# A change to a kernel

A Trainium2 kernel in Tile. Each change is traced through the code before it is run; then its result is given, and at the end why.

## The inputs

The reference program's inputs, by name, type and shape:

~~~text
L0_attn_hidden_states: float32 [2, 1024, 256]
L0_attn_Wqkv_w: float32 [4096, 256]
L0_attn_Wqkv_b: float32 [4096]
L0_attn_lambda_q1: float32 [128]
L0_attn_lambda_k1: float32 [128]
L0_attn_lambda_q2: float32 [128]
L0_attn_lambda_k2: float32 [128]
L0_attn_subln_w: float32 [256]
L0_attn_out_w: float32 [256, 2048]
L0_attn_out_b: float32 [256]
L0_ffn_W1: float32 [1024, 256]
L0_ffn_W2: float32 [256, 1024]
L0_ffn_W3: float32 [1024, 256]
L1_attn_Wq: float32 [256, 256]
L1_attn_bq: float32 [256]
L1_attn_Wk: float32 [256, 256]
L1_attn_bk: float32 [256]
L1_attn_Wv: float32 [256, 256]
L1_attn_bv: float32 [256]
L1_attn_Wo: float32 [256, 256]
L1_attn_bo: float32 [256]
L1_ffn_w12: float32 [8, 256, 256]
L1_ffn_w3: float32 [8, 256, 128]
L1_ffn_router_w: float32 [8, 256]
L1_ffn_expert_bias: float32 [8]
L1_ffn_sw1: float32 [1024, 256]
L1_ffn_sw2: float32 [1024, 256]
L1_ffn_sw3: float32 [256, 1024]
~~~

## The kernel

This version passes the check below.

~~~python
import math
from collections import deque
from contextlib import ExitStack
import concourse.bass as bass
import concourse.tile as tile
from concourse import mybir
from concourse.masks import make_identity
from concourse._compat import with_exitstack
F32 = mybir.dt.float32
AF = mybir.ActivationFunctionType
ALU = mybir.AluOpType
AX = mybir.AxisListType
PSUM = bass.MemoryType.PSUM
P = 128
B, S, D = 2, 1024, 256
NT = B * S
NCH = NT // P
NB = NT // 512
CB = S // P
EPS = 1e-5
NEG = -1.0e30
G = 4
HD = 128
LAMBDA_INIT = 0.8 - 0.6 * math.exp(-0.3 * 1)
QSCALE = HD ** -0.5
FF = 1024
NF = FF // P
NH, DH = 16, 16
NTL = 4
E = 8
@with_exitstack
def block_kernel(ctx: ExitStack, tc: tile.TileContext, t: dict, out: bass.AP):
    nc = tc.nc
    const = ctx.enter_context(tc.tile_pool(name="const", bufs=1))
    xpool = ctx.enter_context(tc.tile_pool(name="xpool", bufs=1))
    xtp = ctx.enter_context(tc.tile_pool(name="xtp", bufs=5))
    small = ctx.enter_context(tc.tile_pool(name="small", bufs=4))
    wf = ctx.enter_context(tc.tile_pool(name="wf", bufs=1))
    ps = ctx.enter_context(tc.tile_pool(name="ps", bufs=2, space=PSUM))
    def ps_wide(name):
        return ps.tile([P, 2, 512], F32, tag="s", name=name, bufs=2)
    def ps_bank(name):
        return ps.tile([P, 512], F32, tag="m", name=name, bufs=4)
    xs = []
    for c in range(NCH):
        xc = xpool.tile([P, D], F32, tag=f"x{c}", name=f"x{c}")
        nc.sync.dma_start(out=xc, in_=t["x"][c * P : (c + 1) * P, :])
        xs.append(xc)
    ident = const.tile([P, P], F32, tag="ident", name="ident")
    make_identity(nc, ident)
    mask_qk = const.tile([P, 2, P], F32, tag="mask_qk", name="mask_qk")
    nc.gpsimd.memset(mask_qk, 0.0)
    nc.gpsimd.affine_select(
        out=mask_qk, in_=mask_qk, compare_op=ALU.is_ge, fill=NEG, base=0,
        pattern=[[0, 2], [-1, P]], channel_multiplier=1,
    )
    mask_kq = const.tile([P, 2, P], F32, tag="mask_kq", name="mask_kq")
    nc.gpsimd.memset(mask_kq, 0.0)
    nc.gpsimd.affine_select(
        out=mask_kq, in_=mask_kq, compare_op=ALU.is_ge, fill=NEG, base=0,
        pattern=[[0, 2], [1, P]], channel_multiplier=-1,
    )
    neg_half = const.tile([P, 2], F32, tag="neg_half", name="neg_half")
    nc.gpsimd.memset(neg_half, -0.5)
    def load(pool, shape, src, name, tag=None, bufs=None):
        w = pool.tile(shape, F32, tag=tag or name, name=name, bufs=bufs)
        nc.sync.dma_start(out=w, in_=src)
        return w
    def rsqrt(dst, src, scale, n):
        nc.gpsimd.tensor_scalar(dst, src, scale, EPS, ALU.mult, ALU.add)
        nc.gpsimd.tensor_tensor(dst, dst, neg_half[:, :n], ALU.pow)
    def layernorm(xc, dst=None):
        st = small.tile([P, 6], F32, tag="ln_st", name="ln_st")
        nc.vector.bn_stats(st, xc)
        mv = small.tile([P, 2], F32, tag="ln_mv", name="ln_mv")
        nc.vector.bn_aggr(mv, st)
        rs = small.tile([P, 1], F32, tag="ln_rs", name="ln_rs")
        rsqrt(rs, mv[:, 1:2], 1.0, 1)
        nc.vector.tensor_scalar(
            xc if dst is None else dst, xc, mv[:, 0:1], rs, ALU.subtract, ALU.mult
        )
    def transposed(blk):
        xt = xtp.tile([P, 2, 512], F32, tag="xt", name=f"xt{blk}")
        for kc in range(2):
            pt = ps_bank("pxt")
            for c in range(4):
                nc.tensor.transpose(
                    pt[:, c * P : (c + 1) * P],
                    xs[blk * 4 + c][:, kc * P : (kc + 1) * P],
                    ident,
                )
            if kc == 0:
                nc.scalar.copy(xt[:, kc, :], pt)
            else:
                nc.vector.tensor_copy(xt[:, kc, :], pt)
        return xt
    def project(dst, w, cols, xt):
        for kc in range(2):
            nc.tensor.matmul(
                dst, lhsT=w[:, kc, cols], rhs=xt[:, kc, :], start=kc == 0, stop=kc == 1
            )
    l0 = ExitStack()
    wgp = l0.enter_context(tc.tile_pool(name="wgp", bufs=2))
    l0c = l0.enter_context(tc.tile_pool(name="l0c", bufs=1))
    qkv = l0.enter_context(tc.tile_pool(name="qkv", bufs=2))
    wk = l0.enter_context(tc.tile_pool(name="wk", bufs=2))
    def load_group(g):
        return load(wgp, [P, 2, 1024], t["wqkv"][g], f"wg{g}", tag="wg")
    wg_next = load_group(0)
    bqk = load(l0c, [P, 24], t["bqk"], "bqk")
    bv = load(l0c, [P, 1024], t["bv"].partition_broadcast(P), "bv")
    lam4 = load(l0c, [P, 4, HD], t["lam"].partition_broadcast(P), "lam4")
    outw = load(l0c, [P, 16, D], t["outw"].rearrange("(c p) n -> p c n", p=P), "outw")
    sub = load(l0c, [P, 2], t["subln"], "sub")
    outb = load(const, [P, D], t["outb"].partition_broadcast(P), "outb")
    w1 = load(wf, [P, 2, FF], t["w1"].rearrange("(k p) f -> p k f", p=P), "w1", tag="wa")
    w3 = load(wf, [P, 2, FF], t["w3"].rearrange("(k p) f -> p k f", p=P), "w3", tag="wb")
    had = load(l0c, [P, P], t["had"], "had")
    bqs = l0c.tile([P, 16], F32, tag="bqs", name="bqs")
    nc.vector.tensor_scalar(bqs, bqk[:, :16], QSCALE, None, ALU.mult)
    lprod = l0c.tile([P, 2, HD], F32, tag="lprod", name="lprod")
    nc.vector.tensor_tensor(lprod, lam4[:, 0:2, :], lam4[:, 2:4, :], ALU.mult)
    lsum = l0c.tile([P, 2], F32, tag="lsum", name="lsum")
    nc.vector.tensor_reduce(lsum, lprod, AX.X, ALU.add)
    lexp = l0c.tile([P, 2], F32, tag="lexp", name="lexp")
    nc.scalar.activation(lexp, lsum, AF.Exp)
    neglam = l0c.tile([P, 1], F32, tag="neglam", name="neglam")
    nc.vector.scalar_tensor_tensor(
        neglam, lexp[:, 1:2], LAMBDA_INIT, lexp[:, 0:1], ALU.subtract, ALU.subtract
    )
    outw_v = outw.rearrange("p (h e) n -> p h e n", e=2)
    for e in range(2):
        nc.gpsimd.tensor_scalar(
            outw_v[:, :, e, :], outw_v[:, :, e, :], sub[:, e : e + 1],
            1.0 - LAMBDA_INIT, ALU.mult, ALU.mult,
        )
    xts = [transposed(blk) for blk in range(NB)]
    for c in range(NCH):
        nc.gpsimd.tensor_tensor(xs[c], xs[c], outb, ALU.add)
    def hadamard_w2():
        raw = qkv.tile([P, NF, D], F32, tag="q", name="w2raw", bufs=3)
        nc.sync.dma_start(out=raw, in_=t["w2"].rearrange("(c p) n -> p c n", p=P))
        tmp = qkv.tile([P, NF, D], F32, tag="q", name="w2tmp", bufs=3)
        dst = wf.tile([P, NF, D], F32, tag="wc", name="w2h")
        for f2 in range(NF // 2):
            pw = ps_bank("pw2")
            for i in range(2):
                nc.tensor.matmul(
                    pw[:, i * D : (i + 1) * D], lhsT=had, rhs=raw[:, 2 * f2 + i, :],
                    start=True, stop=True,
                )
            nc.scalar.copy(
                tmp[:, 2 * f2 : 2 * f2 + 2, :].rearrange("p c n -> p (c n)"), pw
            )
        src, to = tmp, dst
        for h in (1, 2, 4):
            sv = src.rearrange("p (a two h) n -> p a two (h n)", two=2, h=h)
            tv = to.rearrange("p (a two h) n -> p a two (h n)", two=2, h=h)
            nc.gpsimd.tensor_tensor(tv[:, :, 0], sv[:, :, 0], sv[:, :, 1], ALU.add)
            nc.gpsimd.tensor_tensor(tv[:, :, 1], sv[:, :, 0], sv[:, :, 1], ALU.subtract)
            src, to = to, src
        return dst
    def l0_project(g, b, wg):
        qs = []
        for hh in range(2):
            q = qkv.tile([P, 2, S], F32, tag="q", name=f"q{g}{b}{hh}", bufs=3)
            for m in range(2):
                i = 2 * hh + m
                for n in range(2):
                    pq = ps_bank("pq")
                    project(pq, wg, bass.ts(i, P), xts[2 * b + n])
                    nc.scalar.activation(
                        q[:, m, n * 512 : (n + 1) * 512], pq, AF.Identity,
                        bias=bqs[:, 4 * g + i : 4 * g + i + 1], scale=QSCALE,
                    )
            qs.append(q)
        k = qkv.tile([P, 2, S], F32, tag="k", name=f"k{g}{b}")
        for m in range(2):
            for n in range(2):
                pk = ps_bank("pk")
                project(pk, wg, bass.ds(512 + m * P, P), xts[2 * b + n])
                j = 16 + 2 * g + m
                nc.vector.tensor_scalar(
                    k[:, m, n * 512 : (n + 1) * 512], pk, bqk[:, j : j + 1], None, ALU.add
                )
        v = qkv.tile([P, CB, D], F32, tag="v", name=f"v{g}{b}")
        for c in range(CB):
            pv = ps_bank("pv")
            xt = xts[2 * b + c // 4]
            for kc in range(2):
                nc.tensor.matmul(
                    pv[:, :D], lhsT=xt[:, kc, bass.ts(c % 4, P)],
                    rhs=wg[:, kc, 768:1024], start=kc == 0, stop=kc == 1,
                )
            nc.vector.tensor_tensor(
                v[:, c, :], pv[:, :D], bv[:, g * D : (g + 1) * D], ALU.add
            )
        return qs, k, v
    def l0_scores(q, k, qi, hh, r1):
        w = (qi + 1) * P
        es = []
        ssum = small.tile([P, 2], F32, tag="ssum", name="ssum")
        for m in range(2):
            sc = ps_wide("sc")
            scf = sc.rearrange("p a n -> p (a n)")
            for k0 in range(0, w, 512):
                k1 = min(k0 + 512, w)
                nc.tensor.matmul(
                    scf[:, k0:k1], lhsT=q[:, m, bass.ts(qi, P)], rhs=k[:, m, k0:k1],
                    start=True, stop=True,
                )
            nc.vector.tensor_tensor(
                scf[:, w - P : w], scf[:, w - P : w], mask_qk[:, 0, :], ALU.add
            )
            nm = small.tile([P, 1], F32, tag="nm", name="nm")
            nc.vector.tensor_reduce(nm, scf[:, :w], AX.X, ALU.max, negate=True)
            e = wk.tile([P, S], F32, tag=f"e{m}", name=f"e{m}")
            nc.scalar.activation(
                e[:, :w], scf[:, :w], AF.Exp, bias=nm, accum_out=ssum[:, m : m + 1]
            )
            es.append(e)
        rr = small.tile([P, 2], F32, tag="rr", name="rr")
        nc.vector.reciprocal(rr, ssum)
        cf = small.tile([P, 1], F32, tag="cf", name="cf")
        nc.vector.tensor_scalar(
            cf, ssum[:, 0:1], neglam, rr[:, 1:2], ALU.mult, ALU.mult
        )
        nc.vector.tensor_copy(r1[:, hh : hh + 1], rr[:, 0:1])
        nc.vector.scalar_tensor_tensor(
            es[0][:, :w], es[1][:, :w], cf, es[0][:, :w], ALU.mult, ALU.add
        )
        return es[0]
    def l0_values(p, v, qi, hh, po):
        pT = wk.tile([P, S], F32, tag="pT", name="pT")
        for k0 in range(0, qi + 1, 4):
            n = min(4, qi + 1 - k0)
            pt = ps_bank("ppt")
            for i in range(n):
                nc.tensor.transpose(pt[:, bass.ts(i, P)], p[:, bass.ts(k0 + i, P)], ident)
            if k0 == 0:
                nc.scalar.copy(pT[:, : n * P], pt[:, : n * P])
            else:
                nc.vector.tensor_copy(pT[:, k0 * P : (k0 + n) * P], pt[:, : n * P])
        for kc in range(qi + 1):
            nc.tensor.matmul(
                po[:, hh * D : (hh + 1) * D], lhsT=pT[:, bass.ts(kc, P)], rhs=v[:, kc, :],
                start=kc == 0, stop=kc == qi,
            )
    def l0_out(g, c, po, r1):
        ss = small.tile([P, 2], F32, tag="ss", name="ss")
        sq = wk.tile([P, D], F32, tag="sq", name="sq")
        for hh in range(2):
            nc.scalar.activation(
                sq, po[:, hh * D : (hh + 1) * D], AF.Square,
                scale=r1[:, hh : hh + 1], accum_out=ss[:, hh : hh + 1],
            )
        rs = small.tile([P, 2], F32, tag="rs", name="rs")
        rsqrt(rs, ss, 1.0 / D, 2)
        nc.gpsimd.tensor_tensor(rs, rs, r1, ALU.mult)
        on = wk.tile([P, 4, P], F32, tag="on", name="on")
        for hh in range(2):
            nc.vector.tensor_scalar(
                on[:, 2 * hh : 2 * hh + 2, :].rearrange("p c n -> p (c n)"),
                po[:, hh * D : (hh + 1) * D], rs[:, hh : hh + 1], None, ALU.mult,
            )
        pt = ps_bank("pot")
        for i in range(4):
            nc.tensor.transpose(pt[:, bass.ts(i, P)], on[:, i, :], ident)
        oT = wk.tile([P, 4, P], F32, tag="oT", name="oT")
        nc.scalar.copy(oT.rearrange("p c n -> p (c n)"), pt)
        py = ps_bank("py")
        for i in range(4):
            nc.tensor.matmul(
                py[:, :D], lhsT=oT[:, i, :], rhs=outw[:, 4 * g + i, :],
                start=i == 0, stop=i == 3,
            )
        nc.vector.tensor_tensor(xs[c], xs[c], py[:, :D], ALU.add)
        if g == G - 1:
            layernorm(xs[c])
    values, outs = deque(), deque()
    w2h = None
    for g in range(G):
        wg = wg_next
        if g + 1 < G:
            wg_next = load_group(g + 1)
        for b in range(B):
            if g == 1 and b == 0:
                w2h = hadamard_w2()
            qs, k, v = l0_project(g, b, wg)
            for qi in range(CB):
                r1 = small.tile([P, 2], F32, tag="r1", name="r1")
                hold = {}
                for hh in range(2):
                    p = l0_scores(qs[hh], k, qi, hh, r1)
                    if values:
                        values.popleft()()
                    if outs and hh == 1:
                        outs.popleft()()
                    def step(p=p, v=v, qi=qi, hh=hh, hold=hold, g=g, b=b, r1=r1):
                        if hh == 0:
                            hold["po"] = ps_bank("po")
                        l0_values(p, v, qi, hh, hold["po"])
                        if hh == 1:
                            outs.append(lambda: l0_out(g, b * CB + qi, hold["po"], r1))
                    values.append(step)
    while values:
        values.popleft()()
    while outs:
        outs.popleft()()
    l0.close()
    wl = ctx.enter_context(tc.tile_pool(name="wl", bufs=1))
    wq = load(wl, [P, 2, 512], t["wq"].rearrange("(k p) f -> p k f", p=P), "wq")
    wkk = load(wl, [P, 2, 512], t["wk"].rearrange("(k p) f -> p k f", p=P), "wkk")
    wv = load(wl, [P, 2, D], t["wv"].rearrange("(k p) f -> p k f", p=P), "wv")
    wo = load(wl, [P, 2, D], t["wo"].rearrange("(k p) f -> p k f", p=P), "wo")
    bq1 = load(wl, [P, NTL], t["bq1"], "bq1")
    bk1 = load(wl, [P, NTL], t["bk1"], "bk1")
    slope = load(wl, [P, NTL], t["slope"], "slope")
    bv1 = load(wl, [P, D], t["bv1"].partition_broadcast(P), "bv1")
    bo1 = load(wl, [P, D], t["bo1"].partition_broadcast(P), "bo1")
    w12 = load(wl, [P, 2, E * D], t["w12"].rearrange("(k p) f -> p k f", p=P), "w12")
    we3 = load(wl, [P, E, D], t["we3"].rearrange("(e p) n -> p e n", p=P), "we3")
    wr = load(wl, [P, 2, E], t["wr"].rearrange("(k p) e -> p k e", p=P), "wr")
    be = load(wl, [P, E], t["be"].partition_broadcast(P), "be")
    def gated(hp, wp, tag, n, wa, cols_a, wb, cols_b, xt):
        hT = hp.tile([P, n, 512], F32, tag=tag, name=tag)
        for f in range(n):
            pg = ps_wide("pg")
            project(pg[:, 0, :], wa, cols_a(f), xt)
            project(pg[:, 1, :], wb, cols_b(f), xt)
            sg = wp.tile([P, 512], F32, tag="sg", name="sg")
            nc.scalar.activation(sg, pg[:, 0, :], AF.Sigmoid)
            nc.vector.tensor_tensor(sg, sg, pg[:, 0, :], ALU.mult)
            nc.vector.tensor_tensor(hT[:, f, :], sg, pg[:, 1, :], ALU.mult)
        return hT
    with tc.tile_pool(name="h0p", bufs=2) as hp, tc.tile_pool(name="f0p", bufs=3) as wp:
        def f0_down(blk, hT):
            for c in range(4):
                po = ps_bank("pd")
                for f in range(NF):
                    nc.tensor.matmul(
                        po[:, :D], lhsT=hT[:, f, bass.ts(c, P)], rhs=w2h[:, f, :],
                        start=f == 0, stop=f == NF - 1,
                    )
                xc = xs[4 * blk + c]
                nc.vector.tensor_tensor(xc, xc, po[:, :D], ALU.add)
                layernorm(xc)
        prev = None
        for blk in range(NB):
            xt = transposed(blk)
            hT = gated(
                hp, wp, "h", NF, w1, lambda f: bass.ts(f, P), w3, lambda f: bass.ts(f, P), xt
            )
            if prev is not None:
                f0_down(*prev)
            prev = (blk, hT)
        f0_down(*prev)
    sw1 = load(wf, [P, 2, FF], t["sw1"].rearrange("(k p) f -> p k f", p=P), "sw1", tag="wa")
    sw2 = load(wf, [P, 2, FF], t["sw2"].rearrange("(k p) f -> p k f", p=P), "sw2", tag="wb")
    sw3 = load(wf, [P, NF, D], t["sw3"].rearrange("(c p) n -> p c n", p=P), "sw3", tag="wc")
    with ExitStack() as l1:
        l1c = l1.enter_context(tc.tile_pool(name="l1c", bufs=1))
        qk1 = l1.enter_context(tc.tile_pool(name="qk1", bufs=3))
        w1p = l1.enter_context(tc.tile_pool(name="w1p", bufs=2))
        pos = l1c.tile([P, S], F32, tag="pos", name="pos")
        nc.gpsimd.iota(
            pos, pattern=[[1, S]], base=-(S - 1), channel_multiplier=0,
            allow_small_or_imprecise_dtypes=True,
        )
        va = l1c.tile([P, CB, NH, 32], F32, tag="va", name="va")
        nc.gpsimd.memset(va, 0.0)
        nc.gpsimd.memset(va[:, :, :, DH : DH + 1], 1.0)
        mps = []
        for i in range(2):
            mp = l1c.tile([P, CB, 4, 32], F32, tag=f"mp{i}", name=f"mp{i}")
            nc.gpsimd.memset(mp, 0.0)
            mps.append(mp)
        def l1_project(b, tl, xt2):
            q = qk1.tile([P, S], F32, tag="q1", name=f"q1_{b}{tl}")
            k = qk1.tile([P, S], F32, tag="k1", name=f"k1_{b}{tl}")
            al = w1p.tile([P, S], F32, tag="al", name="al")
            nc.vector.tensor_scalar(
                al, pos, slope[:, tl : tl + 1], bk1[:, tl : tl + 1], ALU.mult, ALU.add
            )
            for n in range(2):
                cols = slice(n * 512, (n + 1) * 512)
                pq = ps_bank("pq1")
                project(pq, wq, bass.ts(tl, P), xt2[n])
                nc.vector.tensor_scalar(
                    q[:, cols], pq, bq1[:, tl : tl + 1], DH ** -0.5, ALU.add, ALU.mult
                )
                pk = ps_bank("pk1")
                project(pk, wkk, bass.ts(tl, P), xt2[n])
                nc.vector.tensor_tensor(k[:, cols], al[:, cols], pk, ALU.add)
            return q, k
        def l1_maxima(q, k, mp):
            for half in range(2):
                for qi in range(4 * half, 4 * half + 4):
                    w = (qi + 1) * P
                    parts = []
                    for jp in range(2):
                        dst = mp[:, qi, 2 * jp : 2 * jp + 2, DH + 1 : DH + 2]
                        for k0 in range(0, w, 512):
                            k1 = min(k0 + 512, w)
                            sc = ps_wide("sm")
                            for jj in range(2):
                                r = slice(32 * (2 * jp + jj), 32 * (2 * jp + jj) + 32)
                                nc.tensor.matmul(
                                    sc[:, jj, : k1 - k0], lhsT=q[r, bass.ts(qi, P)],
                                    rhs=k[r, k0:k1], start=True, stop=True,
                                )
                            if k1 == w:
                                d = sc[:, :, k1 - k0 - P : k1 - k0]
                                nc.vector.tensor_tensor(d, d, mask_qk, ALU.add)
                            if w <= 512:
                                to = dst
                            else:
                                to = small.tile([P, 2, 1], F32, tag=f"mx{k0}", name="mx")
                                parts.append(to)
                            nc.vector.tensor_reduce(
                                to, sc[:, :, : k1 - k0], AX.X, ALU.max, negate=True
                            )
                        if w > 512:
                            nc.vector.tensor_tensor(dst, parts[-2], parts[-1], ALU.min)
                pm = ps_bank("pm")
                for i in range(4):
                    nc.tensor.transpose(
                        pm[:, bass.ts(i, P)],
                        mp[:, 4 * half + i, :, :].rearrange("p j e -> p (j e)"), ident,
                    )
                cols = slice(half * 512, (half + 1) * 512)
                nc.vector.tensor_tensor(q[:, cols], q[:, cols], pm, ALU.add)
        def l1_attend(tl, q, k, osb):
            for qb in range(2):
                po = ps_bank("po1")
                nk = 4 * qb + 4
                late = deque()
                for kc in range(nk):
                    q0 = max(kc * P, qb * 512)
                    w = (qb + 1) * 512 - q0
                    for jp in range(2):
                        sc = ps_wide("sk")
                        for jj in range(2):
                            r = slice(32 * (2 * jp + jj), 32 * (2 * jp + jj) + 32)
                            nc.tensor.matmul(
                                sc[:, jj, :w], lhsT=k[r, bass.ts(kc, P)],
                                rhs=q[r, q0 : q0 + w], start=True, stop=True,
                            )
                        if kc >= 4 * qb:
                            nc.vector.tensor_tensor(
                                sc[:, :, :P], sc[:, :, :P], mask_kq, ALU.add
                            )
                        pe = w1p.tile([P, 2, 512], F32, tag="pe", name="pe", bufs=3)
                        nc.scalar.activation(pe[:, :, :w], sc[:, :, :w], AF.Exp)
                        def av(pe=pe, kc=kc, jp=jp, w=w):
                            for jj in range(2):
                                j = 2 * jp + jj
                                nc.tensor.matmul(
                                    po[32 * j : 32 * j + 32, 512 - w :],
                                    lhsT=va[:, kc, 4 * tl + j, :], rhs=pe[:, jj, :w],
                                    start=kc == 0, stop=kc == nk - 1,
                                )
                        late.append(av)
                        if len(late) > 1:
                            late.popleft()()
                while late:
                    late.popleft()()
                oT = w1p.tile([P, 512], F32, tag="oT1", name="oT1")
                nc.scalar.copy(oT, po)
                pt = ps_bank("pt1")
                for i in range(4):
                    nc.tensor.transpose(pt[:, bass.ts(i, P)], oT[:, bass.ts(i, P)], ident)
                pv = pt.rearrange("p (a e) -> p a e", e=32)
                rd = small.tile([P, 16, 1], F32, tag="rd", name="rd")
                nc.vector.reciprocal(rd, pv[:, :, DH : DH + 1])
                for i in range(4):
                    nc.vector.tensor_tensor(
                        osb[:, 4 * qb + i, tl * 64 : tl * 64 + 64].rearrange(
                            "p (j e) -> p j e", e=DH
                        ),
                        pv[:, 4 * i : 4 * i + 4, :DH],
                        rd[:, 4 * i : 4 * i + 4, :].to_broadcast([P, 4, DH]),
                        ALU.mult,
                    )
        def l1_out(c, osb, i):
            pt = ps_bank("pto")
            for kc in range(2):
                nc.tensor.transpose(pt[:, bass.ts(kc, P)], osb[:, i, bass.ts(kc, P)], ident)
            aT = w1p.tile([P, 2, P], F32, tag="aT", name="aT")
            nc.scalar.copy(aT.rearrange("p c n -> p (c n)"), pt[:, :D])
            py = ps_bank("py1")
            for kc in range(2):
                nc.tensor.matmul(
                    py[:, :D], lhsT=aT[:, kc, :], rhs=wo[:, kc, :], start=kc == 0, stop=kc == 1
                )
            nc.vector.tensor_tensor(xs[c], xs[c], py[:, :D], ALU.add)
            layernorm(xs[c])
        for b in range(B):
            xt2 = [transposed(2 * b + n) for n in range(2)]
            for c in range(CB):
                nc.gpsimd.tensor_tensor(xs[b * CB + c], xs[b * CB + c], bo1, ALU.add)
            for c in range(CB):
                pv = ps_bank("pv1")
                for kc in range(2):
                    nc.tensor.matmul(
                        pv[:, :D], lhsT=xt2[c // 4][:, kc, bass.ts(c % 4, P)],
                        rhs=wv[:, kc, :], start=kc == 0, stop=kc == 1,
                    )
                nc.vector.tensor_tensor(
                    va[:, c, :, :DH],
                    pv[:, :D].rearrange("p (h e) -> p h e", e=DH),
                    bv1.rearrange("p (h e) -> p h e", e=DH),
                    ALU.add,
                )
            osb = w1p.tile([P, CB, D], F32, tag="osb", name="osb", bufs=1)
            prev = None
            for tl in range(NTL):
                q, k = l1_project(b, tl, xt2)
                l1_maxima(q, k, mps[tl % 2])
                if prev is not None:
                    l1_attend(*prev, osb)
                prev = (tl, q, k)
            l1_attend(*prev, osb)
            for c in range(CB):
                l1_out(b * CB + c, osb, c)
    with tc.tile_pool(name="h1p", bufs=2) as hp, tc.tile_pool(name="f1p", bufs=3) as wp:
        rank = wp.tile([P, 4, E], F32, tag="rank", name="rank", bufs=1)
        nc.gpsimd.iota(
            rank, pattern=[[0, 4], [-1, E]], base=E, channel_multiplier=0,
            allow_small_or_imprecise_dtypes=True,
        )
        def route(xt):
            def tl(name, n=E):
                return small.tile([P, 4, n], F32, tag="rt_" + name, name="rt_" + name, bufs=2)
            def wide(a):
                return a.to_broadcast([P, 4, E])
            pr = ps_bank("pr")
            prv = pr[:, : 4 * E].rearrange("p (c e) -> p c e", e=E)
            for c in range(4):
                for kc in range(2):
                    nc.tensor.matmul(
                        prv[:, c, :], lhsT=xt[:, kc, bass.ts(c, P)], rhs=wr[:, kc, :],
                        start=kc == 0, stop=kc == 1,
                    )
            sc = tl("sc")
            nc.scalar.activation(sc, prv, AF.Sigmoid)
            sel = tl("sel")
            nc.vector.tensor_tensor(
                sel, sc, be.unsqueeze(1).to_broadcast([P, 4, E]), ALU.add
            )
            picked = []
            for i in range(2):
                mx = tl(f"mx{i}", 1)
                nc.vector.tensor_reduce(mx, sel, AX.X, ALU.max)
                cand = tl(f"cand{i}")
                nc.vector.tensor_tensor(cand, sel, wide(mx), ALU.is_equal)
                nc.vector.tensor_tensor(cand, cand, rank, ALU.mult)
                first = tl(f"first{i}", 1)
                nc.vector.tensor_reduce(first, cand, AX.X, ALU.max)
                oh = tl(f"oh{i}")
                nc.vector.tensor_tensor(oh, cand, wide(first), ALU.is_equal)
                picked.append(oh)
                if i == 0:
                    nc.vector.scalar_tensor_tensor(
                        sel, oh, -3.0e38, sel, ALU.mult, ALU.add
                    )
            comb = tl("comb")
            nc.vector.tensor_tensor(comb, picked[0], picked[1], ALU.add)
            nc.vector.tensor_tensor(comb, comb, sc, ALU.mult)
            tot = tl("tot", 1)
            nc.vector.tensor_reduce(tot, comb, AX.X, ALU.add)
            nc.vector.tensor_scalar(tot, tot, 1e-9, None, ALU.add)
            nc.vector.reciprocal(tot, tot)
            nc.vector.tensor_tensor(comb, comb, wide(tot), ALU.mult)
            return comb
        def f1_down(blk, hS, hR, comb):
            for c in range(4):
                xc = xs[4 * blk + c]
                po = ps_bank("pd1")
                for f in range(NF):
                    nc.tensor.matmul(
                        po[:, :D], lhsT=hS[:, f, bass.ts(c, P)], rhs=sw3[:, f, :],
                        start=f == 0, stop=f == NF - 1,
                    )
                nc.vector.tensor_tensor(xc, xc, po[:, :D], ALU.add)
                for e2 in range(E // 2):
                    pe = ps_bank("pe1")
                    for i in range(2):
                        nc.tensor.matmul(
                            pe[:, i * D : (i + 1) * D],
                            lhsT=hR[:, 2 * e2 + i, bass.ts(c, P)], rhs=we3[:, 2 * e2 + i, :],
                            start=True, stop=True,
                        )
                    for i in range(2):
                        e = 2 * e2 + i
                        nc.vector.scalar_tensor_tensor(
                            xc, pe[:, i * D : (i + 1) * D], comb[:, c, e : e + 1], xc,
                            ALU.mult, ALU.add,
                        )
                y = wp.tile([P, D], F32, tag="y", name="y")
                layernorm(xc, y)
                c0 = (4 * blk + c) * P
                nc.sync.dma_start(out=out[c0 : c0 + P, :], in_=y)
        prev = None
        for blk in range(NB):
            xt = transposed(blk)
            comb = route(xt)
            hS = gated(
                hp, wp, "hs", NF, sw1, lambda f: bass.ts(f, P), sw2, lambda f: bass.ts(f, P), xt
            )
            hR = gated(
                hp, wp, "hr", E, w12, lambda f: bass.ds(f * D, P),
                w12, lambda f: bass.ds(f * D + P, P), xt,
            )
            if prev is not None:
                f1_down(*prev)
            prev = (blk, hS, hR, comb)
        f1_down(*prev)
def _arrays(i):
    import numpy as np
    a = {k: np.asarray(v) for k, v in i.items()}
    f = np.float32
    w = a["L0_attn_Wqkv_w"]
    groups = []
    for g in range(G):
        rows = np.concatenate(
            [
                w[g * 512 : (g + 1) * 512],
                w[2048 + g * 256 : 2048 + (g + 1) * 256],
                w[3072 + g * 256 : 3072 + (g + 1) * 256],
            ]
        )
        groups.append(rows.T.reshape(2, P, 1024).transpose(1, 0, 2))
    bias = a["L0_attn_Wqkv_b"]
    had = np.ones((1, 1), f)
    while had.shape[0] < P:
        had = np.block([[had, had], [had, -had]]).astype(f)
    had = had * f(1.0 / np.sqrt(FF))
    def padded(m):
        p = np.zeros((D, NH, 32), f)
        p[:, :, :DH] = m.reshape(D, NH, DH)
        return p.reshape(D, NH * 32)
    def rows(v, at=None, value=0.0):
        p = np.zeros((NTL, 4, 32), f)
        p[:, :, :DH] = v.reshape(NTL, 4, DH)
        if at is not None:
            p[:, :, at] = value
        return p.reshape(NTL, P).T
    start = 2 ** (-(2 ** (-(math.log2(NH) - 3))))
    slopes = np.array([start * start**h for h in range(NH)], dtype=f)
    slope = np.zeros((NTL, 4, 32), f)
    slope[:, :, DH] = slopes.reshape(NTL, 4)
    d = {
        "x": a["L0_attn_hidden_states"].reshape(NT, D),
        "wqkv": np.stack(groups),
        "bqk": bias[:3072].reshape(24, P).T,
        "bv": bias[3072:],
        "lam": np.stack(
            [a["L0_attn_lambda_" + n] for n in ("q1", "q2", "k1", "k2")]
        ),
        "outw": a["L0_attn_out_w"].T,
        "outb": a["L0_attn_out_b"],
        "subln": a["L0_attn_subln_w"].reshape(2, P).T,
        "w1": a["L0_ffn_W1"].T,
        "w3": a["L0_ffn_W3"].T,
        "w2": a["L0_ffn_W2"].T,
        "had": had,
        "wq": padded(a["L1_attn_Wq"]),
        "wk": padded(a["L1_attn_Wk"]),
        "wv": a["L1_attn_Wv"],
        "wo": a["L1_attn_Wo"],
        "bq1": rows(a["L1_attn_bq"], DH, DH**0.5),
        "bk1": rows(a["L1_attn_bk"], DH + 1, 1.0),
        "slope": slope.reshape(NTL, P).T,
        "bv1": a["L1_attn_bv"],
        "bo1": a["L1_attn_bo"],
        "w12": a["L1_ffn_w12"].reshape(E * D, D).T,
        "we3": a["L1_ffn_w3"].transpose(0, 2, 1).reshape(E * P, D),
        "wr": a["L1_ffn_router_w"].T,
        "be": a["L1_ffn_expert_bias"],
        "sw1": a["L1_ffn_sw1"].T,
        "sw2": a["L1_ffn_sw2"].T,
        "sw3": a["L1_ffn_sw3"].T,
    }
    return {k: np.ascontiguousarray(v) for k, v in d.items()}
def kernel(**inputs):
    import concourse.bacc as _bacc
    import concourse.tile as _tile
    from concourse.bass_utils import run_bass_kernel_spmd as _run
    nc = _bacc.Bacc("TRN2", target_bir_lowering=False, num_devices=1)
    arrays, args = {}, {}
    for name, a in _arrays(inputs).items():
        arrays[f"in_{name}_dram"] = a
        args[name] = nc.dram_tensor(
            f"in_{name}_dram", a.shape, mybir.dt.from_np(a.dtype), kind="ExternalInput"
        ).ap()
    out = nc.dram_tensor("out_dram", (NT, D), F32, kind="ExternalOutput").ap()
    with _tile.TileContext(nc) as tc:
        block_kernel(tc, args, out)
    r = _run(nc, [arrays], core_ids=[0])
    return r.results[0]["out_dram"].reshape(B, S, D)
~~~

## The check

Each version is built for the chip and then run in the instruction-level simulator with its race detector on. The run must end, and the outputs must be finite and agree with the reference within bounds. A version can fail by a data race, a semaphore race, a deadlock, NaN or inf, wrong values, a read of memory that it has not written, or a refusal by the build. The simulator fills memory that was never written with NaN and refuses most reads of bytes that still belong to an earlier tile. Tile gives a tile its slot at its first write; tiles of one tag take their slots in the order in which the code first writes them, while other ready work may be reordered; a deadlock over slots is found when the kernel is built.

## Change 1, to the kernel above

~~~diff
--- before.py
+++ after.py
@@ -7,6 +7,7 @@
 from concourse.masks import make_identity
 from concourse._compat import with_exitstack
 F32 = mybir.dt.float32
+F32R = mybir.dt.float32r
 AF = mybir.ActivationFunctionType
 ALU = mybir.AluOpType
 AX = mybir.AxisListType
@@ -27,13 +28,16 @@
 NF = FF // P
 NH, DH = 16, 16
 NTL = 4
+RP = DH + 1
+RS = 4 * RP
+RM = RS + 2
 E = 8
 @with_exitstack
 def block_kernel(ctx: ExitStack, tc: tile.TileContext, t: dict, out: bass.AP):
     nc = tc.nc
     const = ctx.enter_context(tc.tile_pool(name="const", bufs=1))
     xpool = ctx.enter_context(tc.tile_pool(name="xpool", bufs=1))
-    xtp = ctx.enter_context(tc.tile_pool(name="xtp", bufs=5))
+    xtp = ctx.enter_context(tc.tile_pool(name="xtp", bufs=4))
     small = ctx.enter_context(tc.tile_pool(name="small", bufs=4))
     wf = ctx.enter_context(tc.tile_pool(name="wf", bufs=1))
     ps = ctx.enter_context(tc.tile_pool(name="ps", bufs=2, space=PSUM))
@@ -318,8 +322,6 @@
     slope = load(wl, [P, NTL], t["slope"], "slope")
     bv1 = load(wl, [P, D], t["bv1"].partition_broadcast(P), "bv1")
     bo1 = load(wl, [P, D], t["bo1"].partition_broadcast(P), "bo1")
-    w12 = load(wl, [P, 2, E * D], t["w12"].rearrange("(k p) f -> p k f", p=P), "w12")
-    we3 = load(wl, [P, E, D], t["we3"].rearrange("(e p) n -> p e n", p=P), "we3")
     wr = load(wl, [P, 2, E], t["wr"].rearrange("(k p) e -> p k e", p=P), "wr")
     be = load(wl, [P, E], t["be"].partition_broadcast(P), "be")
     def gated(hp, wp, tag, n, wa, cols_a, wb, cols_b, xt):
@@ -360,27 +362,42 @@
     sw3 = load(wf, [P, NF, D], t["sw3"].rearrange("(c p) n -> p c n", p=P), "sw3", tag="wc")
     with ExitStack() as l1:
         l1c = l1.enter_context(tc.tile_pool(name="l1c", bufs=1))
-        qk1 = l1.enter_context(tc.tile_pool(name="qk1", bufs=3))
+        qk1 = l1.enter_context(tc.tile_pool(name="qk1", bufs=2))
         w1p = l1.enter_context(tc.tile_pool(name="w1p", bufs=2))
         pos = l1c.tile([P, S], F32, tag="pos", name="pos")
         nc.gpsimd.iota(
             pos, pattern=[[1, S]], base=-(S - 1), channel_multiplier=0,
             allow_small_or_imprecise_dtypes=True,
         )
+        identr = l1c.tile([P, P], F32R, tag="identr", name="identr")
+        nc.vector.tensor_copy(identr, ident)
+        maskr = l1c.tile([P, P], F32R, tag="maskr", name="maskr")
+        nc.vector.tensor_copy(maskr, mask_qk[:, 0, :])
         va = l1c.tile([P, CB, NH, 32], F32, tag="va", name="va")
         nc.gpsimd.memset(va, 0.0)
         nc.gpsimd.memset(va[:, :, :, DH : DH + 1], 1.0)
-        mps = []
+        stacks = []
         for i in range(2):
-            mp = l1c.tile([P, CB, 4, 32], F32, tag=f"mp{i}", name=f"mp{i}")
-            nc.gpsimd.memset(mp, 0.0)
-            mps.append(mp)
-        def l1_project(b, tl, xt2):
-            q = qk1.tile([P, S], F32, tag="q1", name=f"q1_{b}{tl}")
-            k = qk1.tile([P, S], F32, tag="k1", name=f"k1_{b}{tl}")
-            al = w1p.tile([P, S], F32, tag="al", name="al")
-            nc.vector.tensor_scalar(
-                al, pos, slope[:, tl : tl + 1], bk1[:, tl : tl + 1], ALU.mult, ALU.add
+            qs_ = l1c.tile([P, 4, S], F32R, tag=f"qs{i}", name=f"qs{i}")
+            ks_ = l1c.tile([P, 4, S], F32R, tag=f"ks{i}", name=f"ks{i}")
+            nc.gpsimd.memset(ks_[64:96, :, :].bitcast(F32), 1.0)
+            stacks.append((qs_, ks_))
+        def stack(dst, f, order):
+            hi = w1p.tile([P, S], F32R, tag="hi", name="hi", bufs=1)
+            nc.scalar.copy(hi, f)
+            nc.gpsimd.tensor_tensor(f.bitcast(F32R), f, hi.bitcast(F32), ALU.subtract)
+            for j in range(4):
+                for i, part in enumerate(order):
+                    src = (hi.bitcast(F32), f)[part]
+                    nc.sync.dma_start(
+                        out=dst[i * RP : (i + 1) * RP, j, :].bitcast(F32),
+                        in_=src[32 * j : 32 * j + RP, :],
+                    )
+        def l1_project(b, tl, xt2, qst, kst):
+            q = qk1.tile([P, S], F32, tag="f1", name=f"q1_{b}{tl}")
+            k = qk1.tile([P, S], F32, tag="f1", name=f"k1_{b}{tl}")
+            nc.gpsimd.tensor_scalar(
+                k, pos, slope[:, tl : tl + 1], bk1[:, tl : tl + 1], ALU.mult, ALU.add
             )
             for n in range(2):
                 cols = slice(n * 512, (n + 1) * 512)
@@ -391,46 +408,63 @@
                 )
                 pk = ps_bank("pk1")
                 project(pk, wkk, bass.ts(tl, P), xt2[n])
-                nc.vector.tensor_tensor(k[:, cols], al[:, cols], pk, ALU.add)
-            return q, k
-        def l1_maxima(q, k, mp):
+                nc.vector.tensor_tensor(k[:, cols], k[:, cols], pk, ALU.add)
+            stack(qst, q, (0, 0, 1, 1))
+            stack(kst, k, (0, 1, 0, 1))
+        def l1_maxima(qst, kst):
+            mx = small.tile([P, CB, 4], F32, tag="mx", name="mx", bufs=2)
+            mp = small.tile([P, CB, 4, 2], F32, tag="mp", name="mp", bufs=2)
             for half in range(2):
                 for qi in range(4 * half, 4 * half + 4):
                     w = (qi + 1) * P
-                    parts = []
                     for jp in range(2):
-                        dst = mp[:, qi, 2 * jp : 2 * jp + 2, DH + 1 : DH + 2]
+                        dst = mx[:, qi, 2 * jp : 2 * jp + 2]
+                        parts = []
                         for k0 in range(0, w, 512):
                             k1 = min(k0 + 512, w)
                             sc = ps_wide("sm")
                             for jj in range(2):
-                                r = slice(32 * (2 * jp + jj), 32 * (2 * jp + jj) + 32)
+                                j = 2 * jp + jj
                                 nc.tensor.matmul(
-                                    sc[:, jj, : k1 - k0], lhsT=q[r, bass.ts(qi, P)],
-                                    rhs=k[r, k0:k1], start=True, stop=True,
+                                    sc[:, jj, : k1 - k0],
+                                    lhsT=qst[:RS, j, bass.ts(qi, P)],
+                                    rhs=kst[:RS, j, k0:k1], start=True, stop=k1 < w,
                                 )
-                            if k1 == w:
-                                d = sc[:, :, k1 - k0 - P : k1 - k0]
-                                nc.vector.tensor_tensor(d, d, mask_qk, ALU.add)
+                                if k1 == w:
+                                    nc.tensor.matmul(
+                                        sc[:, jj, k1 - k0 - P : k1 - k0],
+                                        lhsT=identr, rhs=maskr, start=False, stop=True,
+                                    )
                             if w <= 512:
                                 to = dst
                             else:
-                                to = small.tile([P, 2, 1], F32, tag=f"mx{k0}", name="mx")
+                                to = small.tile([P, 2], F32, tag=f"mx{k0}", name="mxp")
                                 parts.append(to)
                             nc.vector.tensor_reduce(
-                                to, sc[:, :, : k1 - k0], AX.X, ALU.max, negate=True
+                                to.unsqueeze(2), sc[:, :, : k1 - k0], AX.X, ALU.max,
+                                negate=True,
                             )
                         if w > 512:
                             nc.vector.tensor_tensor(dst, parts[-2], parts[-1], ALU.min)
+                h4 = slice(4 * half, 4 * half + 4)
+                nc.vector.tensor_copy(mp[:, h4, :, 0].bitcast(F32R), mx[:, h4, :])
+                nc.vector.tensor_tensor(
+                    mp[:, h4, :, 1], mx[:, h4, :], mp[:, h4, :, 0], ALU.subtract
+                )
                 pm = ps_bank("pm")
                 for i in range(4):
                     nc.tensor.transpose(
-                        pm[:, bass.ts(i, P)],
+                        pm[:8, bass.ts(i, P)],
                         mp[:, 4 * half + i, :, :].rearrange("p j e -> p (j e)"), ident,
                     )
-                cols = slice(half * 512, (half + 1) * 512)
-                nc.vector.tensor_tensor(q[:, cols], q[:, cols], pm, ALU.add)
-        def l1_attend(tl, q, k, osb):
+                mT = w1p.tile([8, 512], F32, tag="mT", name="mT")
+                nc.scalar.copy(mT, pm[:8, :])
+                for j in range(4):
+                    nc.sync.dma_start(
+                        out=qst[RS:RM, j, half * 512 : (half + 1) * 512].bitcast(F32),
+                        in_=mT[2 * j : 2 * j + 2, :],
+                    )
+        def l1_attend(tl, qst, kst, osb):
             for qb in range(2):
                 po = ps_bank("po1")
                 nk = 4 * qb + 4
@@ -438,34 +472,37 @@
                 for kc in range(nk):
                     q0 = max(kc * P, qb * 512)
                     w = (qb + 1) * 512 - q0
+                    pes = []
                     for jp in range(2):
                         sc = ps_wide("sk")
                         for jj in range(2):
-                            r = slice(32 * (2 * jp + jj), 32 * (2 * jp + jj) + 32)
+                            j = 2 * jp + jj
                             nc.tensor.matmul(
-                                sc[:, jj, :w], lhsT=k[r, bass.ts(kc, P)],
-                                rhs=q[r, q0 : q0 + w], start=True, stop=True,
+                                sc[:, jj, :w], lhsT=kst[:RM, j, bass.ts(kc, P)],
+                                rhs=qst[:RM, j, q0 : q0 + w], start=True, stop=True,
                             )
+                        pe = w1p.tile([P, 2, 512], F32, tag="pe", name="pe", bufs=4)
+                        nc.scalar.activation(pe[:, :, :w], sc[:, :, :w], AF.Exp)
                         if kc >= 4 * qb:
-                            nc.vector.tensor_tensor(
-                                sc[:, :, :P], sc[:, :, :P], mask_kq, ALU.add
+                            nc.gpsimd.affine_select(
+                                out=pe[:, :, :P], in_=pe[:, :, :P], compare_op=ALU.is_ge,
+                                fill=0.0, base=0, pattern=[[0, 2], [1, P]],
+                                channel_multiplier=-1,
                             )
-                        pe = w1p.tile([P, 2, 512], F32, tag="pe", name="pe", bufs=3)
-                        nc.scalar.activation(pe[:, :, :w], sc[:, :, :w], AF.Exp)
-                        def av(pe=pe, kc=kc, jp=jp, w=w):
-                            for jj in range(2):
-                                j = 2 * jp + jj
-                                nc.tensor.matmul(
-                                    po[32 * j : 32 * j + 32, 512 - w :],
-                                    lhsT=va[:, kc, 4 * tl + j, :], rhs=pe[:, jj, :w],
-                                    start=kc == 0, stop=kc == nk - 1,
-                                )
-                        late.append(av)
-                        if len(late) > 1:
-                            late.popleft()()
+                        pes.append(pe)
+                    def av(pes=pes, kc=kc, w=w):
+                        for j in range(4):
+                            nc.tensor.matmul(
+                                po[32 * j : 32 * j + 32, 512 - w :],
+                                lhsT=va[:, kc, 4 * tl + j, :], rhs=pes[j // 2][:, j % 2, :w],
+                                start=kc == 0, stop=kc == nk - 1,
+                            )
+                    late.append(av)
+                    if len(late) > 1:
+                        late.popleft()()
                 while late:
                     late.popleft()()
-                oT = w1p.tile([P, 512], F32, tag="oT1", name="oT1")
+                oT = w1p.tile([P, 512], F32, tag="oT1", name="oT1", bufs=1)
                 nc.scalar.copy(oT, po)
                 pt = ps_bank("pt1")
                 for i in range(4):
@@ -486,7 +523,7 @@
             pt = ps_bank("pto")
             for kc in range(2):
                 nc.tensor.transpose(pt[:, bass.ts(kc, P)], osb[:, i, bass.ts(kc, P)], ident)
-            aT = w1p.tile([P, 2, P], F32, tag="aT", name="aT")
+            aT = w1p.tile([P, 2, P], F32, tag="aT", name="aT", bufs=1)
             nc.scalar.copy(aT.rearrange("p c n -> p (c n)"), pt[:, :D])
             py = ps_bank("py1")
             for kc in range(2):
@@ -515,15 +552,18 @@
             osb = w1p.tile([P, CB, D], F32, tag="osb", name="osb", bufs=1)
             prev = None
             for tl in range(NTL):
-                q, k = l1_project(b, tl, xt2)
-                l1_maxima(q, k, mps[tl % 2])
+                qst, kst = stacks[tl % 2]
+                l1_project(b, tl, xt2, qst, kst)
+                l1_maxima(qst, kst)
                 if prev is not None:
                     l1_attend(*prev, osb)
-                prev = (tl, q, k)
+                prev = (tl, qst, kst)
             l1_attend(*prev, osb)
             for c in range(CB):
                 l1_out(b * CB + c, osb, c)
     with tc.tile_pool(name="h1p", bufs=2) as hp, tc.tile_pool(name="f1p", bufs=3) as wp:
+        w12 = load(wp, [P, 2, E * D], t["w12"].rearrange("(k p) f -> p k f", p=P), "w12", bufs=1)
+        we3 = load(wp, [P, E, D], t["we3"].rearrange("(e p) n -> p e n", p=P), "we3", bufs=1)
         rank = wp.tile([P, 4, E], F32, tag="rank", name="rank", bufs=1)
         nc.gpsimd.iota(
             rank, pattern=[[0, 4], [-1, E]], base=E, channel_multiplier=0,
@@ -670,7 +710,7 @@
         "wv": a["L1_attn_Wv"],
         "wo": a["L1_attn_Wo"],
         "bq1": rows(a["L1_attn_bq"], DH, DH**0.5),
-        "bk1": rows(a["L1_attn_bk"], DH + 1, 1.0),
+        "bk1": rows(a["L1_attn_bk"]),
         "slope": slope.reshape(NTL, P).T,
         "bv1": a["L1_attn_bv"],
         "bo1": a["L1_attn_bo"],
~~~

### Trace

1. The diff in order.
- `F32R`, `RP`=17, `RS`=68, `RM`=70; `xtp` drops from 5 to 4 slots.
- `w12` and `we3` move from `wl` to `f1p`.
- `qk1` drops to 2 slots; `identr`, `maskr` are added; two `(qs, ks)` stacks [P,4,S] replace `mps`.
- `stack` splits a tile into `hi` and a residual and scatters both by DMA.
- `l1_project` uses tag `f1`; gpsimd writes the alibi part into `k`.
- `l1_maxima` masks by a matmul, collects `mx`, splits it in `mp`, transposes to 8 rows and sends them to stack rows 68:70.
- `l1_attend` uses the stacks, takes `Exp` first and masks with `affine_select` after; `pe` gets 4 slots, `av` is per `kc`.
- `oT1`, `aT` go to one slot; the loop uses `stacks[tl % 2]`; `bk1` loses its one-row.

2. Does SBUF overflow in layer 1? In bytes per partition:
- `const` 3616, `xpool` 16384, `xtp` 16384, `wf` 24576: 60960.
- `wl` 14528: 75488.
- `l1c` 4096+512+512+16384+4·16384 = 87040: 162528.
- `qk1` 8192: 170720.
- `w1p` hi 4096, mT 4096, pe 16384, oT1 2048, aT 1024, osb 8192 = 35840: 206560.
- `small`, in 32-byte units, about 4672: 211232.

The Trainium skill's SBUF page gives about 208 KiB usable, 212992. It fits by about 1.7 KiB. In the last phase `h1p` (64 KiB) with 24 KiB of weights replaces the layer 1 pools and is smaller.

3. Do four `xt` slots suffice? Layer 0 holds `xts` 0..3, exactly four. The next `transposed` comes after the last layer 0 reader. Layer 1 holds two per batch. No cycle arises.

4. Who writes the stack bytes read by `qst[:RS]` and `kst[:RM]`? `stack` writes `dst[i * RP : (i + 1) * RP, j, :]`, for i=0..3 rows 0:17, 17:34, 34:51, 51:68. `kst` rows 68 and 69 come from `memset(ks_[64:96, :, :].bitcast(F32), 1.0)`; rows 64:68 are overwritten by later DMAs that Tile orders. `qst[RS:RM]` gets both halves from `mT[2 * j : 2 * j + 2, :]` before attend is written. All 70 rows are covered.

5. Is the product complete? Orders (0,0,1,1) and (0,1,0,1) give hi·hi, hi·lo, lo·hi, lo·lo. Row 16 of q is (0+4)·0.25 = 1; row 16 of k is slope·pos. `src[32 * j : 32 * j + RP]` takes 17 rows of head j, including row 16. The dropped row 17 is replaced by rows 68 and 69 carrying minus the maximum. The algebra agrees.

6. Is the mask matmul legal in PSUM? `sc[:, jj]` is one bank. The first matmul has `start=True` and covers `k1 - k0` columns; `start=False` then adds `maskr` on the last 128 of those, whose bits are set. For qi=0 both cover columns 0:128; for qi=7 the first chunk has `stop=True` and the second gets the mask on 384:512. The accumulation rule of the skill's PSUM page holds. Zero times -1e30 is zero, so the mask stays finite.

7. Do slots cycle? `f1`, 2 slots: q and k of one tl; the next pair waits for the stack DMAs, already written. `hi`, 1 slot: k's copy waits on q's DMAs. `pe`, 4 slots: at kc=2 the tiles of kc=0 must be free; `av` of kc=0 was issued after kc=1's scores, before kc=2. `stacks[0]` is rewritten at tl=2, after attend(0) was issued in trip tl=1. These close.

8. Are the new gpsimd operands legal? `k`, `pos`, `f`, `hi` and `pe` are all SBUF; no gpsimd instruction names PSUM. The PSUM reads go to vector and scalar.

9. `mp`: the hi half is written with `.bitcast(F32R)`, then the residual reads it; the transpose yields rows 2j+e. `mp[:, 4 * half + i]` is fully written by both halves' instructions before the transpose. Closed.

10. What does `Exp` see now? Previously `mask_kq` was added to `sc` before `Exp`, so future keys became exp(-1e30)=0. Now the line is `nc.scalar.activation(pe[:, :, :w], sc[:, :, :w], AF.Exp)`, and only afterwards `affine_select(... fill=0.0 ...)`. The exponent for a future key is s(q,k) minus the maximum over keys at or before q, so it has no upper bound of zero.

11. How large is it? `start` is 2^(-(2^(-1))) = 0.7071, and `slopes[0]` = 0.7071. In a diagonal block the query column 0 meets key partition 127: the position part is 0.7071·127 = 89.80 above its own diagonal score. fp32 exp overflows above 88.72. Distance 126 gives 89.10, distance 125 gives 88.39. The content part must lower the difference by about 1.1 to avoid overflow at distance 127. There are 8 diagonal blocks for each of 2 batches for head 0, so 16 pairs at 127, 32 at 126 and 48 at 125. With content scores of ordinary spread of either sign, some pair exceeds the bound. Head 1, slope 0.5, reaches 63.5 in the position part.

12. Does the inf reach the output? `affine_select` fills pe[:, :, :P] where query minus key is negative, exactly those elements, before `av` reads. The output would be finite. The inf nevertheless stands in `pe` as an instruction's written result, and the check's failures include NaN or inf arising on the way. Whether the simulator stops there is not shown by a line.

13. Forecast: ordering, space and coverage close. The standing fault is the overflow of `Exp` ahead of the mask, in head 0 of tl=0, first met at the diagonal block kc=0. If inf in an intermediate is tolerated, the version passes with right values; a builder objection to rounded operands behind `.bitcast(F32)` is a smaller doubt. An inf on the way is the likelier end.

Verdict before the run: it produces NaN or inf (chance of passing: 35 in 100).

### Result

The version produced NaN or inf.

~~~text
NonfiniteError: dt.float32@sk_8451_set:[[1024, 128], [1, 1024]]_acted has 8 nonfinite elements, 0.006103515625%
~~~

## Trying a fix

Steps 10 and 11 found this fault. The message's `sk_8451` is a score tile from `l1_attend`, its `_acted` value the result of `Exp`; 8 of 128 · 1024 elements are the printed 0.006103515625%. Step 12's later fill comes too late. A repair must mask before `Exp`.

~~~diff
--- before.py
+++ after.py
@@ -480,14 +480,13 @@
                             nc.tensor.matmul(
                                 sc[:, jj, :w], lhsT=kst[:RM, j, bass.ts(kc, P)],
-                                rhs=qst[:RM, j, q0 : q0 + w], start=True, stop=True,
+                                rhs=qst[:RM, j, q0 : q0 + w], start=True, stop=kc < 4 * qb,
                             )
+                            if kc >= 4 * qb:
+                                nc.tensor.matmul(
+                                    sc[:, jj, :P], lhsT=maskr, rhs=identr,
+                                    start=False, stop=True,
+                                )
                         pe = w1p.tile([P, 2, 512], F32, tag="pe", name="pe", bufs=4)
                         nc.scalar.activation(pe[:, :, :w], sc[:, :, :w], AF.Exp)
-                        if kc >= 4 * qb:
-                            nc.gpsimd.affine_select(
-                                out=pe[:, :, :P], in_=pe[:, :, :P], compare_op=ALU.is_ge,
-                                fill=0.0, base=0, pattern=[[0, 2], [1, P]],
-                                channel_multiplier=-1,
-                            )
                         pes.append(pe)
                     def av(pes=pes, kc=kc, w=w):
~~~

With `maskr` as `lhsT` and `identr` as `rhs`, the product is the transposed mask, keys on partitions and queries on columns, so each future key gets about -1e30 before `Exp` and becomes zero. Both tiles exist, so the space total stays. The first matmul sets the written bits, and `l1_maxima` already adds its mask this way. What remains is a fault hidden later, such as accuracy of the split stacks or a race over their DMAs. Chance of passing: 85 in 100.

The patched version passed the check.

The pass confirms that masking before `Exp` removes the overflow and that nothing behind it failed the check; the patched version was not run on a chip. The patch cures the fault, since the overflowing values are no longer computed. The sentence that a repair must mask before `Exp` is too strict: capping the exponent below the overflow bound before `Exp`, with `affine_select` kept after it, would also leave no inf (not run). It gives up the change's masking on gpsimd after `Exp` and puts extra matmuls in the diagonal blocks. `mask_kq` is still built although its last reader went with change 1; its lines can go.

## Why change 1 failed

The deciding rule is the check's: the result of an activation must be finite, even where a later instruction overwrites it. Before the change `mask_kq` was added to `sc` ahead of `Exp`, so a future key's exponent was about -1e30. The maximum in rows `RS:RM` covers only keys at or before the query and protects no others. By the code, `affine_select` replaces those elements before `av` reads them, so chip output should stay finite (not run).

The trace in hindsight. Steps 10 and 11 decided it, and their counts hold: recounting gives the same 16, 32 and 48 pairs.

The failing run settles step 12's doubt, which rested on a rule of the simulator that no line showed: it stops at an inf in the result of an activation, even one that `affine_select` would replace before `av` reads it. The pass settles step 13's doubt about rounded operands behind `.bitcast(F32)`, and step 2's conclusion that the tiles fit, since the patch adds no tile. Step 13's `kc=0` remains open: the message's full-width tile also fits `kc=4` at `qb=1`.

To carry over. When a causal mask moves from before `Exp` to after it, bound the exponent of the masked elements from all that the score holds, here the positional slope times the distance within the block plus the spread of the content scores, because the subtracted maximum does not cover them: it was taken over unmasked keys only, and until then the mask kept the others from overflowing. This check rejects an inf in the result of an activation even if the next instruction overwrites it.
